# A change to a kernel

A Trainium2 kernel in Tile for eight cores. Each change is traced through the code before it is run; then its result is given, and at the end why.

## The inputs

From the reference program:

~~~python
kernel_name = 'mk_recurrent_d1_jaxref_r4_32292f'
~~~

The reference program's inputs, by name, type and shape, before any split over the cores:

~~~text
L0_attn_x: bfloat16 [1, 4096, 256]
L0_attn_ln_gamma: bfloat16 [256]
L0_attn_ln_beta: bfloat16 [256]
L0_attn_W_up: bfloat16 [256, 256]
L0_attn_b_up: bfloat16 [256]
L0_attn_conv_w: bfloat16 [128, 1, 3]
L0_attn_conv_b: bfloat16 [128]
L0_attn_W_delta: bfloat16 [128, 128]
L0_attn_b_delta: bfloat16 [128]
L0_attn_W_B: bfloat16 [128, 64]
L0_attn_W_C: bfloat16 [128, 64]
L0_attn_A_log: bfloat16 [128, 64]
L0_attn_D: bfloat16 [128]
L0_attn_W_down: bfloat16 [128, 256]
L0_attn_b_down: bfloat16 [256]
L0_ffn_gate: bfloat16 [256, 8]
L0_ffn_experts_w1: bfloat16 [8, 256, 1024]
L0_ffn_experts_w2: bfloat16 [8, 1024, 256]
L0_ffn_experts_w3: bfloat16 [8, 256, 1024]
~~~

## The kernel

This version passes the check below.

~~~python
import numpy as np
import ml_dtypes
from contextlib import ExitStack
from concourse import mybir, bass
F = mybir.dt.float32
B = mybir.dt.bfloat16
U32 = mybir.dt.uint32
A = mybir.ActivationFunctionType
O = mybir.AluOpType
ET = mybir.EngineType
G = [list(range(8))]
CAP = 160
NE = 8
BF = ml_dtypes.bfloat16
EPS = 1e-5
def input_shard_spec():
    return {"L0_attn_A_log": (("core_a", "core_b", "hbm"), None)}
def _consts():
    ident = np.eye(128)
    tri = (np.arange(128)[:, None] < np.arange(128)[None, :]).astype(np.float64)
    ones = np.ones((128, 128))
    sely = np.zeros((128, 8, 16))
    selb = np.zeros((64, 8, 128))
    for j in range(8):
        for dd in range(2):
            sely[dd * 64:(dd + 1) * 64, j, 2 * j + dd] = 1
            for q in range(4):
                selb[q * 16 + 2 * j + dd, j, dd * 64:(dd + 1) * 64] = 1
    iota = np.broadcast_to(np.arange(CAP), (128, CAP))
    c = np.concatenate([ident, tri, ones, sely.reshape(128, -1), iota], axis=1)
    return c.astype(BF), selb.reshape(64, -1).astype(BF)
def kernel(tc, ins, outs):
    nc = tc.nc
    x = ins["L0_attn_x"]
    cb_np, selb_np = _consts()
    cb_d = nc.inline_tensor(cb_np, name="cbf")
    selb_d = nc.inline_tensor(selb_np, name="selbd")
    slot = np.stack([np.arange(128), 128 + np.arange(128) % 32], axis=1)
    fconst = np.concatenate(
        [np.eye(128), np.broadcast_to(np.arange(8), (128, 8)), slot], axis=1
    ).astype(np.float32)
    cf_d = nc.inline_tensor(fconst, name="cf32")
    mask_np = np.ones((8, 128), np.float32)
    mask_np[0] = 0
    mask_d = nc.inline_tensor(mask_np, name="hmask")
    with ExitStack() as st:
        cp = st.enter_context(tc.sbuf_pool(name="cp", bufs=1))
        wp = st.enter_context(tc.sbuf_pool(name="wp", bufs=3))
        xp = st.enter_context(tc.sbuf_pool(name="xp", bufs=1))
        fst = ExitStack()
        st1 = ExitStack()
        tp = fst.enter_context(tc.sbuf_pool(name="tp", bufs=1))
        ps = st.enter_context(tc.psum_pool(name="ps", bufs=1))
        dp = st.enter_context(tc.tile_pool(name="dr", bufs=1, space=bass.MemoryType.DRAM))
        st.enter_context(tc.manual_schedule(engines={ET.Activation, ET.SP, ET.Pool, ET.DVE, ET.PE}))
        nc.scalar.preload_act_table_set("natural_log_exp_and_others")
        pid = nc.sync.partition_id()
        xt = cp.tile([128, 6, 256], B, name="xt")
        nc.vector.memset(xt[:, 1, :], 0.0)
        nc.vector.memset(xt[:, 5, :], 0.0)
        xr = x[0].rearrange("(p r q) h -> r q p h", p=4, r=8, q=128)
        xq = x[0].rearrange("(t q) h -> t q h", q=128)
        xh = x[0, 7 * 128:31 * 128].rearrange("(p r q) h -> r p q h", p=3, r=8, q=128)
        nc.sync.dma_start(out=xt[:, 0, :], in_=xr[bass.ds(pid, 1), :, 0, :].rearrange("o q h -> (o q) h"))
        nc.sync.dma_start(out=xt[0:2, 1, :], in_=xq[bass.ds((pid + 31) % 32, 1), 126:128, :].rearrange("o q h -> (o q) h"))
        nc.sync.dma_start(out=xt[:, 2:5, :], in_=xr[bass.ds(pid, 1), :, 1:4, :].rearrange("o q p h -> (o q) p h"))
        for p in range(3):
            nc.sync.dma_start(out=xt[2 * p:2 * p + 2, 5, :], in_=xh[bass.ds(pid, 1), p, 126:128, :].rearrange("o q h -> (o q) h"))
        hm = cp.tile([128, 1], F, name="hm")
        nc.sync.dma_start(out=hm[:], in_=mask_d[bass.ds(pid, 1), :].rearrange("o q -> q o"))
        wup = tp.tile([128, 2, 256], B, name="wup")
        nc.scalar.dma_start(out=wup[:], in_=ins["L0_attn_W_up"].rearrange("(k p) d -> p k d", p=128))
        gam = cp.tile([128, 2], B, name="gam")
        bet = cp.tile([128, 2], B, name="bet")
        bup = cp.tile([128, 2], B, name="bup")
        nc.scalar.dma_start(out=gam[:], in_=ins["L0_attn_ln_gamma"].rearrange("(k p) -> p k", p=128))
        nc.scalar.dma_start(out=bet[:], in_=ins["L0_attn_ln_beta"].rearrange("(k p) -> p k", p=128))
        nc.scalar.dma_start(out=bup[:], in_=ins["L0_attn_b_up"].rearrange("(k p) -> p k", p=128))
        cf = cp.tile([128, 138], F, name="cf")
        nc.gpsimd.dma_start(out=cf[:], in_=cf_d[:, :])
        identf = cf[:, 0:128]
        iota8 = cf[:, 128:136]
        slotid = cf[:, 136:138]
        vec = cp.tile([128, 6], B, name="vec")
        nc.scalar.dma_start(out=vec[:, 0:3], in_=ins["L0_attn_conv_w"].rearrange("d o k -> d (o k)"))
        for i, nm in enumerate(("L0_attn_conv_b", "L0_attn_b_delta", "L0_attn_D")):
            (nc.gpsimd if i else nc.scalar).dma_start(out=vec[:, 3 + i:4 + i], in_=ins[nm].rearrange("(p o) -> p o", o=1))
        wdl = cp.tile([128, 128], B, name="wdl")
        nc.gpsimd.dma_start(out=wdl[:], in_=ins["L0_attn_W_delta"][:, :])
        wb2 = cp.tile([128, 2, 64], B, name="wb2")
        wc2 = cp.tile([128, 2, 64], B, name="wc2")
        nc.gpsimd.dma_start(out=wb2[:, 0, :], in_=ins["L0_attn_W_B"][:, :])
        nc.gpsimd.dma_start(out=wc2[:, 0, :], in_=ins["L0_attn_W_C"][:, :])
        selbt = cp.tile([64, 8, 128], B, name="selbt")
        nc.sync.dma_start(out=selbt[:], in_=selb_d[:, :].rearrange("p (j c) -> p j c", j=8))
        cb = cp.tile([128, 3 * 128 + 128 + CAP], B, name="cb")
        nc.sync.dma_start(out=cb[:], in_=cb_d[:, :])
        ident = cb[:, 0:128]
        tri = cb[:, 128:256]
        ones = cb[:, 256:384]
        sely = cb[:, 384:512].rearrange("p (j c) -> p j c", j=8)
        iota = cb[:, 512:512 + CAP]
        gtb = cp.tile([128, 2, 8], B, name="gtb")
        nc.sync.dma_start(out=gtb[:], in_=ins["L0_ffn_gate"].rearrange("(k p) e -> p k e", p=128))
        alog = tp.tile([8, 128], B, name="alog")
        nc.sync.dma_start(out=alog[:], in_=ins["L0_attn_A_log"].rearrange("(j dd) n -> j (dd n)", dd=2))
        w1t, w3t, w2t = {}, {}, {}
        def load_w(e):
            w1t[e] = wp.tile([128, 2, 1024], B, name="w1", tag="w1")
            w3t[e] = wp.tile([128, 2, 1024], B, name="w3", tag="w3")
            w2t[e] = wp.tile([128, 8, 256], B, name="w2", tag="w2")
            nc.sync.dma_start(out=w1t[e][:], in_=ins["L0_ffn_experts_w1"][e].rearrange("(k p) i -> p k i", p=128))
            nc.sync.dma_start(out=w3t[e][:], in_=ins["L0_ffn_experts_w3"][e].rearrange("(k p) i -> p k i", p=128))
            nc.sync.dma_start(out=w2t[e][:], in_=ins["L0_ffn_experts_w2"][e].rearrange("(c p) h -> p c h", p=128))
        eps = cp.tile([128, 2], F, name="eps")
        nc.vector.memset(eps[:, 0:1], EPS)
        nc.vector.memset(eps[:, 1:2], EPS * EPS)
        for h in (wb2, wc2):
            nc.gpsimd.tensor_copy(out=h[:, 1, :], in_=h[:, 0, :])
        st6 = cp.tile([128, 6, 6], F, name="st6")
        mv = cp.tile([128, 6, 2], F, name="mv")
        lnw = cp.tile([128, 6], F, name="lnw")
        rs12 = cp.tile([128, 6], F, name="rs12")
        nb12 = cp.tile([128, 6], F, name="nb12")
        yn = tp.tile([128, 6, 256], F, name="yn")
        def ln(s0, s1):
            for t in range(s0, s1):
                nc.vector.bn_stats(out=st6[:, t, :], in_=xt[:, t, :])
            for t in range(s0, s1):
                nc.vector.bn_aggr(out=mv[:, t, :], in_=st6[:, t, :])
        def ln_act(s0, s1):
            sl = slice(s0, s1)
            nc.scalar.activation(out=lnw[:, sl], in_=mv[:, sl, 1], func=A.Ln, bias=eps[:, 1:2], scale=1.0 + EPS)
            nc.scalar.activation(out=rs12[:, sl], in_=lnw[:, sl], func=A.Exp, scale=-0.5)
        def ln_norm(s0, s1, eng):
            sl = slice(s0, s1)
            nc.vector.scalar_tensor_tensor(out=nb12[:, sl], in0=mv[:, sl, 0], scalar=-1.0, in1=rs12[:, sl], op0=O.mult, op1=O.mult)
            for t in range(s0, s1):
                eng.tensor_scalar(out=yn[:, t, :], in0=xt[:, t, :], scalar1=rs12[:, t:t + 1], scalar2=nb12[:, t:t + 1], op0=O.mult, op1=O.add)
        ln(0, 2)
        ln_act(0, 2)
        gamf = cp.tile([128, 2], F, name="gamf")
        nc.vector.tensor_copy(out=gamf[:], in_=gam[:])
        wupg = cp.tile([128, 2, 256], B, name="wupg")
        for k in range(2):
            nc.vector.tensor_scalar(out=wupg[:, k, :], in0=wup[:, k, :], scalar1=gamf[:, k:k + 1], scalar2=None, op0=O.mult)
        ln_norm(0, 2, nc.vector)
        pm = ps.tile([128, 2], F, name="pm", tag="M")
        for c in range(2):
            for k in range(2):
                nc.tensor.matmul(pm[:, c:c + 1], lhsT=wup[:, k, c * 128:(c + 1) * 128], rhs=bet[:, k:k + 1], start=k == 0, stop=k == 1)
        bias_up = cp.tile([128, 2], F, name="bias_up")
        nc.vector.tensor_tensor(out=bias_up[:], in0=pm[:], in1=bup[:], op=O.add)
        vf = cp.tile([128, 6], F, name="vf")
        nc.vector.tensor_copy(out=vf[:], in_=vec[:])
        yn32 = tp.tile([128, 2, 4, 128], F, name="yn32")
        ub = cp.tile([128, 4, 128], B, name="ub")
        yb, dlt, dud, dlt_c, dud_c = {}, [], [], {}, {}
        B2 = [cp.tile([128, 8, 128], B, name=f"B2_{p}") for p in range(4)]
        C2 = [cp.tile([128, 8, 128], B, name=f"C2_{p}") for p in range(4)]
        fr = {}
        def front_up(g, p0, n, slots, hs):
            yT = [ps.tile([128, n, 130], F, name=f"yT{k}", tag="Gp", bufs=4) for k in range(2)]
            for k in range(2):
                nc.tensor.transpose(yT[k][:, :, 0:2], yn[0:2 * n, hs, k * 128:(k + 1) * 128], identf[0:2 * n, 0:2 * n])
                for i, s in enumerate(slots):
                    nc.tensor.transpose(yT[k][:, i, 2:130], yn[:, s, k * 128:(k + 1) * 128], identf)
            ynb = cp.tile([128, 2, n, 130], B, name=f"ynb{g}")
            yb[g] = ynb
            nc.vector.tensor_copy(out=ynb[:, 0], in_=yT[0][:])
            nc.scalar.activation(out=ynb[:, 1], in_=yT[1][:], func=A.Copy)
            for k in range(2):
                nc.scalar.activation(out=yn32[:, k, p0:p0 + n], in_=yT[k][:, :, 2:130], func=A.Copy)
        def front_conv(g, p0, n):
            ynb = yb[g]
            lp = ps.tile([128, n, 130], F, name="lp", tag="Gp", bufs=4)
            for k in range(2):
                nc.tensor.matmul(lp[:], lhsT=wupg[:, k, 0:128], rhs=ynb[:, k], start=k == 0, stop=k == 1)
            lf = tp.tile([128, n, 130], F, name=f"lf{g}")
            nc.vector.tensor_scalar(out=lf[:], in0=lp[:], scalar1=bias_up[:, 0:1], scalar2=None, op0=O.add)
            if g == 0:
                nc.vector.tensor_scalar(out=lf[:, 0, 0:2], in0=lf[:, 0, 0:2], scalar1=hm[:], scalar2=None, op0=O.mult)
            c1 = tp.tile([128, n, 128], F, name=f"c1{g}")
            nc.vector.tensor_scalar(out=c1[:], in0=lf[:, :, 2:130], scalar1=vf[:, 2:3], scalar2=vf[:, 3:4], op0=O.mult, op1=O.add)
            nc.vector.scalar_tensor_tensor(out=c1[:], in0=lf[:, :, 1:129], scalar=vf[:, 1:2], in1=c1[:], op0=O.mult, op1=O.add)
            nc.vector.scalar_tensor_tensor(out=c1[:], in0=lf[:, :, 0:128], scalar=vf[:, 0:1], in1=c1[:], op0=O.mult, op1=O.add)
            eu = tp.tile([128, n, 128], F, name=f"eu{g}")
            nc.vector.tensor_scalar(out=eu[:], in0=c1[:], scalar1=-80.0, scalar2=None, op0=O.max)
            nc.scalar.activation(out=eu[:], in_=eu[:], func=A.Exp, scale=-1.0)
            nc.scalar.activation(out=eu[:], in_=eu[:], func=A.Ln, bias=1.0)
            nc.scalar.activation(out=eu[:], in_=eu[:], func=A.Exp, scale=-1.0)
            fr[g, 0] = (c1, eu)
        def front_u(g, p0, n):
            c1, eu = fr[g, 0]
            u = ub[:, p0:p0 + n, :]
            nc.vector.tensor_tensor(out=u, in0=c1[:], in1=eu[:], op=O.mult)
        def front_delta(g, p0, n):
            u = ub[:, p0:p0 + n, :]
            zd = ps.tile([128, n, 128], F, name="zd", tag="Gp", bufs=4)
            nc.tensor.matmul(zd[:], lhsT=wdl[:], rhs=u, start=True, stop=True)
            bps = ps.tile([128, n, 128], F, name="bps", tag="M2", bufs=1)
            nc.tensor.matmul(bps[:], lhsT=wb2[:].rearrange("p a b -> p (a b)"), rhs=u, start=True, stop=True)
            cps = ps.tile([128, n, 128], F, name="cps", tag="M", bufs=1)
            nc.tensor.matmul(cps[:], lhsT=wc2[:].rearrange("p a b -> p (a b)"), rhs=u, start=True, stop=True)
            az = tp.tile([128, n, 128], F, name=f"az{g}")
            nc.scalar.activation(out=az[:], in_=zd[:], func=A.Abs, bias=vf[:, 4:5])
            nc.scalar.activation(out=az[:], in_=az[:], func=A.Exp, scale=-1.0)
            nc.scalar.activation(out=az[:], in_=az[:], func=A.Ln, bias=1.0)
            dlf = tp.tile([128, n, 128], F, name=f"dlf{g}")
            nc.vector.tensor_scalar(out=dlf[:], in0=zd[:], scalar1=vf[:, 4:5], scalar2=0.0, op0=O.add, op1=O.max)
            b2l = tp.tile([128, n, 128], B, name=f"b2l{g}")
            nc.vector.tensor_copy(out=b2l[:], in_=bps[:])
            c2l = tp.tile([128, n, 128], B, name=f"c2l{g}")
            nc.scalar.activation(out=c2l[:], in_=cps[:], func=A.Copy)
            nc.vector.tensor_tensor(out=dlf[:], in0=dlf[:], in1=az[:], op=O.add)
            dul = tp.tile([128, n, 128], B, name=f"dul{g}")
            nc.vector.tensor_tensor(out=dul[:], in0=dlf[:], in1=u, op=O.mult)
            hl = tp.tile([128, 2, n, 128], B, name=f"hl{g}")
            nc.vector.tensor_copy(out=hl[:, 0], in_=dlf[:])
            nc.vector.tensor_tensor(out=hl[:, 1], in0=dlf[:], in1=hl[:, 0], op=O.subtract)
            fr[g, 1] = (b2l, c2l, dul, hl)
        exd = {}
        dus = tp.tile([16, 1, 8, 128], B, name="dus")
        for g, (p0, n) in enumerate(((0, 1), (1, 3))):
            exd[g] = (cp.tile([64, n, 8, 128], B, name=f"dlt{g}"), dp.tile([16, n, 8, 128], B, name=f"dud{g}"))
            for i in range(n):
                dlt_c[p0 + i] = (exd[g][0], i)
                dud_c[p0 + i] = (exd[g][1], i)
        def ex_outs(g, p0, n):
            return ([dus[:]] if g == 0 else []) + [exd[g][0][:], exd[g][1][:]] + [B2[p][:] for p in range(p0, p0 + n)] + [C2[p][:] for p in range(p0, p0 + n)]
        def ex_send(cc, g, p0, n):
            dl_t, du_t = exd[g]
            b2l, c2l, dul, hl = fr[g, 1]
            pat = "R (S a) q c -> S a q R c"
            S = cc.sems
            i1 = 0
            for q in range(4):
                i1 += cc.remote_dma_broadcast_einops(dl_t[16 * q:16 * q + 16], hl[:, q % 2], remote_sem=S[1], rearrange=pat)
            if g == 0:
                i2 = cc.remote_dma_broadcast_einops(dus[:], dul[:], remote_sem=S[4], rearrange=pat)
            ib, ic = [], []
            for i in range(n):
                ib.append(cc.remote_dma_broadcast_einops(B2[p0 + i][:], b2l[:, i], remote_sem=S[2 + 2 * i], repeat="R p c -> S p R c"))
                ic.append(cc.remote_dma_broadcast_einops(C2[p0 + i][:], c2l[:, i], remote_sem=S[3 + 2 * i], repeat="R p c -> S p R c"))
                if i == 0:
                    i0 = cc.remote_dma_broadcast_einops(du_t[:], dul[:], remote_sem=S[0], rearrange=pat)
            cc.wait_inc(S[0], i0, acquire=[du_t[:]])
            cc.wait_inc(S[1], i1, acquire=[dl_t[:]])
            if g == 0:
                cc.wait_inc(S[4], i2, acquire=[dus[:]])
            for i in range(n):
                cc.wait_inc(S[2 + 2 * i], ib[i], acquire=[B2[p0 + i][:]])
                cc.wait_inc(S[3 + 2 * i], ic[i], acquire=[C2[p0 + i][:]])
        with tc.collective(replica_groups=G, shared_outs=ex_outs(0, 0, 1), sems=5) as cc:
            front_up(0, 0, 1, [0], 1)
            ln(2, 4)
            front_conv(0, 0, 1)
            ln(4, 6)
            ln_act(2, 6)
            front_u(0, 0, 1)
            ln_norm(2, 6, nc.gpsimd)
            front_delta(0, 0, 1)
            ex_send(cc, 0, 0, 1)
        pa = ps.tile([128, 8], B, name="pa", tag="M")
        nc.tensor.transpose(pa[:, 0:8], alog[:], ident[0:8, 0:8])
        aneg = cp.tile([128, 8], F, name="aneg")
        nc.scalar.activation(out=aneg[:], in_=pa[:], func=A.Exp)
        nc.vector.tensor_scalar(out=aneg[:], in0=aneg[:], scalar1=-1.0, scalar2=None, op0=O.mult)
        last = cp.tile([128, 8], F, name="last")
        dub, dAs, ypsd, bs = {}, {}, {}, {}
        def load_du(p, q):
            du_t, i = dud_c[p]
            t = xp.tile([128, 2, 1024], B, name="dub", tag="dub", bufs=4)
            dub[p, q] = t
            for dd in range(2):
                src = du_t[:].rearrange("(j dd) q r c -> dd q j (r c)", dd=2)[dd:dd + 1, i, 2 * q:2 * q + 2, :]
                nc.sync.dma_start(out=t[64 * dd:64 * dd + 64], in_=src.broadcast_to((64, 2, 1024)))
        def ex(s):
            p, j = divmod(s, 8)
            dl_t, i = dlt_c[p]
            dA = xp.tile([128, 1024], F, name="dA", tag="dA", bufs=7)
            dAs[s] = dA
            dls = [ps.tile([128, 512], F, name=f"dl{hh}", tag="dl" if hh == 0 else "M2") for hh in range(2)]
            for hh in range(2):
                nc.tensor.matmul(dls[hh][:], lhsT=selbt[32 * hh:32 * hh + 32, j, :], rhs=dl_t[32 * hh:32 * hh + 32, i, 4 * hh:4 * hh + 4, :],
                                 start=True, stop=True, tile_position=(32 * hh, 0))
            for hh in range(2):
                nc.scalar.activation(out=dA[:, hh * 512:(hh + 1) * 512], in_=dls[hh][:], func=A.Exp, scale=aneg[:, j:j + 1])
        def bstep(s):
            p, j = divmod(s, 8)
            b = xp.tile([128, 1024], B, name="b", tag="b", bufs=4)
            bs[s] = b
            if s < 2:
                for hh in range(2):
                    t = ps.tile([128, 512], F, name=f"dup{hh}", tag="Y" if hh else "M")
                    nc.tensor.matmul(t[:], lhsT=selbt[0:16, j, :], rhs=dus[:, 0, 4 * hh:4 * hh + 4, :], start=True, stop=True)
                    nc.vector.tensor_tensor(out=b[:, 512 * hh:512 * hh + 512], in0=B2[p][:, 4 * hh:4 * hh + 4, :].rearrange("p a b -> p (a b)"), in1=t[:], op=O.mult)
                return
            nc.gpsimd.tensor_tensor(out=b[:], in0=B2[p][:].rearrange("p a b -> p (a b)"), in1=dub[p, j // 2][:, j % 2, :], op=O.mult)
        hs, chs = {}, {}
        def hstep(s):
            p, j = divmod(s, 8)
            h = xp.tile([128, 1024], B, name="h", tag="h", bufs=3)
            hs[s] = h
            nc.vector.tensor_tensor_scan(out=h[:], data0=dAs[s][:], data1=bs[s][:], initial=0.0 if p == 0 else last[:, j:j + 1], op0=O.mult, op1=O.add)
        def chstep(s):
            p, j = divmod(s, 8)
            h = hs[s]
            if p < 3:
                nc.vector.tensor_copy(out=last[:, j:j + 1], in_=h[:, 1023:1024])
            ch = xp.tile([128, 1024], B, name="ch", tag="ch", bufs=3)
            chs[s] = ch
            eng = nc.gpsimd if s % 2 == 1 and s < 30 else nc.vector
            eng.tensor_tensor(out=ch[:], in0=C2[p][:].rearrange("p a b -> p (a b)"), in1=h[:], op=O.mult)
        def ystep(s):
            p, j = divmod(s, 8)
            if j == 0:
                ypsd[p] = ps.tile([128, 512], F, name="yps", tag="Y", bufs=1)
            for hh in range(2):
                nc.tensor.matmul(ypsd[p][32 * hh:32 * hh + 16, :], lhsT=sely[:, j, :], rhs=chs[s][:, hh * 512:(hh + 1) * 512],
                                 start=j == 0, stop=j == 7, tile_position=(0, 32 * hh))
        nex, nb, nl = [0], [0], [1]
        ysb, yT_in = {}, {}
        def yevac(p):
            y = xp.tile([16, 8, 128], B, name="ysb", tag="ysb", bufs=1)
            for hh in range(2):
                nc.vector.tensor_copy(out=y[:, 4 * hh:4 * hh + 4, :], in_=ypsd[p][32 * hh:32 * hh + 16, :].rearrange("p (a b) -> p a b", a=4))
            ysb[p] = y
        def LD(k=1):
            for _ in range(k):
                if nl[0] < 16:
                    load_du(nl[0] // 4, nl[0] % 4)
                    nl[0] += 1
        def E(k=1):
            for _ in range(k):
                if nex[0] < 32:
                    ex(nex[0])
                    nex[0] += 1
        def bpre(k):
            while nb[0] < min(32, k):
                bstep(nb[0])
                nb[0] += 1
        def slot(s, nE=0, units=(), mid=None, b=3):
            bpre(min(s + b, max(nb[0], s + b)))
            if s >= 10 and s % 8 == 2:
                yevac(s // 8 - 1)
            if s < 32:
                hstep(s)
            for e, i in units:
                unit_mm(e, i)
            if 0 <= s - 2 < 32:
                ystep(s - 2)
            E(nE)
            if 0 <= s - 1 < 32:
                chstep(s - 1)
            for e, i in units:
                unit_hid(e, i)
            if mid:
                mid()
            if s >= 10 and s % 8 == 2:
                send_y(s // 8 - 1)
            if s % 2 == 1 and s > 2:
                LD()
        def send_y(p):
            yr = cp.tile([128, 128], B, name=f"yr{p}")
            with tc.collective(replica_groups=G, shared_outs=[yr[:]], sems=1) as cc:
                i = cc.remote_dma_broadcast_einops(yr[:], ysb[p][:], remote_sem=cc.sems[0], rearrange="R a S c -> S (R a) c")
                cc.wait_inc(cc.sems[0], i, acquire=[yr[:]])
            yT_in[p] = yr
        load_w(0)
        LD(3)
        c1x = tc.collective(replica_groups=G, shared_outs=ex_outs(1, 1, 3), sems=8)
        cc1 = st1.enter_context(c1x)
        front_up(1, 1, 3, [2, 3, 4], 5)
        E(1)
        bpre(1)
        E(1)
        def mid0():
            front_conv(1, 1, 3)
            bpre(2)
        slot(0, 0, (), mid0, b=1)
        slot(1, 1, b=2)
        front_u(1, 1, 3)
        gtf = cp.tile([128, 2, 8], F, name="gtf")
        nc.vector.tensor_copy(out=gtf[:], in_=gtb[:])
        lnv = cp.tile([128, 6], F, name="lnv")
        rstd1 = cp.tile([128, 6], F, name="rstd1")
        std2 = cp.tile([128, 6], F, name="std2")
        nc.scalar.activation(out=lnv[:], in_=mv[:, :, 1], func=A.Ln, bias=eps[:, 0:1])
        nc.scalar.activation(out=rstd1[:], in_=lnv[:], func=A.Exp, scale=-0.5)
        nc.scalar.activation(out=std2[:], in_=lnw[:], func=A.Exp, scale=0.5)
        nc.vector.tensor_tensor(out=std2[:], in0=std2[:], in1=rstd1[:], op=O.mult)
        TS = [0, 2, 3, 4]
        lg = ps.tile([128, 4, 8], F, name="lg", tag="M")
        for p in range(4):
            for k in range(2):
                nc.tensor.matmul(lg[:, p, :], lhsT=yn32[:, k, p], rhs=gtf[:, k, :], start=k == 0, stop=k == 1)
        L = cp.tile([128, 4, 8], F, name="L")
        for p in range(4):
            nc.vector.tensor_scalar(out=L[:, p, :], in0=lg[:, p, :], scalar1=std2[:, TS[p]:TS[p] + 1], scalar2=None, op0=O.mult)
        m8 = cp.tile([128, 4, 8], F, name="m8")
        ix = cp.tile([128, 4, 8], U32, name="ix")
        for p in range(4):
            nc.vector.max(out=m8[:, p, :], in_=L[:, p, :])
            nc.vector.max_index(out=ix[:, p, :], in_max=m8[:, p, :], in_values=L[:, p, :])
        ixf = cp.tile([128, 4, 2], F, name="ixf")
        nc.vector.tensor_copy(out=ixf[:], in_=ix[:, :, 0:2])
        oh = [cp.tile([128, 4, 8], F, name=f"oh{i}") for i in range(2)]
        i8b = iota8.unsqueeze(1).broadcast_to((128, 4, 8))
        for i in range(2):
            nc.vector.tensor_tensor(out=oh[i][:], in0=i8b, in1=ixf[:, :, i:i + 1].broadcast_to((128, 4, 8)), op=O.is_equal)
        sel = cp.tile([128, 4, 8], B, name="sel")
        nc.vector.tensor_tensor(out=sel[:], in0=oh[0][:], in1=oh[1][:], op=O.add)
        dm = cp.tile([128, 4], F, name="dm")
        nc.vector.tensor_tensor(out=dm[:], in0=m8[:, :, 1], in1=m8[:, :, 0], op=O.subtract)
        w12 = cp.tile([128, 2, 4], F, name="w12")
        e2 = cp.tile([128, 4], F, name="e2")
        nc.scalar.activation(out=e2[:], in_=dm[:], func=A.Exp)
        nc.vector.tensor_scalar(out=w12[:, 0, :], in0=e2[:], scalar1=1.0, scalar2=None, op0=O.add)
        nc.vector.reciprocal(out=w12[:, 0, :], in_=w12[:, 0, :])
        nc.vector.tensor_tensor(out=w12[:, 1, :], in0=e2[:], in1=w12[:, 0, :], op=O.mult)
        for i in range(2):
            nc.vector.tensor_tensor(out=oh[i][:], in0=oh[i][:], in1=w12[:, i, :].unsqueeze(2).broadcast_to((128, 4, 8)), op=O.mult)
        tokw = cp.tile([128, 4, 8], F, name="tokw")
        nc.vector.tensor_tensor(out=tokw[:], in0=oh[0][:], in1=oh[1][:], op=O.add)
        slot(2, 1, b=3)
        front_delta(1, 1, 3)
        E(1)
        bpre(6)
        ex_send(cc1, 1, 1, 3)
        st1.close()
        slot(3, 2)
        pp = ps.tile([128, 4, 8], F, name="pp", tag="M")
        for p in range(4):
            for p2 in range(p + 1):
                nc.tensor.matmul(pp[:, p, :], lhsT=tri if p2 == p else ones, rhs=sel[:, p2, :], start=p2 == 0, stop=p2 == p)
        pos = cp.tile([128, 4, 8], F, name="pos")
        nc.vector.scalar_tensor_tensor(out=pos[:], in0=pp[:], scalar=1.0, in1=sel[:], op0=O.add, op1=O.mult)
        nc.vector.tensor_scalar(out=pos[:], in0=pos[:], scalar1=-1.0, scalar2=None, op0=O.add)
        posd = dp.tile([32, 128], B, name="posd")
        ptp = ps.tile([32, 128], F, name="ptp", tag="M")
        nc.tensor.transpose(ptp[:], pos[:].rearrange("p a b -> p (a b)"), identf)
        ptb = cp.tile([32, 128], B, name="ptb")
        nc.vector.tensor_copy(out=ptb[:], in_=ptp[:])
        nc.scalar.dma_start(out=posd[:], in_=ptb[:])
        nb1 = cp.tile([128, 6], F, name="nb1")
        nc.vector.scalar_tensor_tensor(out=nb1[:], in0=mv[:, :, 0], scalar=-1.0, in1=rstd1[:], op0=O.mult, op1=O.mult)
        xnb = cp.tile([128, 4, 256], B, name="xnb")
        for p in range(4):
            s = TS[p]
            nc.vector.tensor_scalar(out=xnb[:, p, :], in0=xt[:, s, :], scalar1=rstd1[:, s:s + 1], scalar2=nb1[:, s:s + 1], op0=O.mult, op1=O.add)
        tokwb = cp.tile([128, 4, 8], B, name="tokwb")
        nc.vector.tensor_copy(out=tokwb[:], in_=tokw[:])
        sr = cp.tile([128, 4, 128], B, name="sr")
        us = cp.tile([128, 4, 128], B, name="us")
        def right():
            rp = ps.tile([128, 4, 128], F, name="rp", tag="Gp", bufs=4)
            for g, (a, b) in enumerate(((0, 1), (1, 4))):
                for k in range(2):
                    nc.tensor.matmul(rp[:, a:b, :], lhsT=wupg[:, k, 128:256], rhs=yb[g][:, k, :, 2:130], start=k == 0, stop=k == 1)
            nc.scalar.activation(out=sr[:], in_=rp[:], func=A.Silu, bias=bias_up[:, 1:2])
            nc.vector.scalar_tensor_tensor(out=us[:], in0=ub[:], scalar=vf[:, 5:6], in1=sr[:], op0=O.mult, op1=O.mult)
        fst.close()
        sp = st.enter_context(tc.sbuf_pool(name="sp", bufs=1, reuse_waits="tile"))
        PT = sp.tile([128, NE, 2, 4, 128], B, name="PT")
        eo = sp.tile([128, NE, 2, 256], B, name="eo")
        wsf = cp.tile([128, NE, 2], F, name="wsf")
        xg, hid = {}, {}
        UN = [(0, 1, 2), (3, 4, 5), (6, 7)]
        def gather(e):
            P = sp.tile([128, 4, CAP], B, name="P", tag="P", bufs=2)
            for p in range(4):
                nc.vector.tensor_scalar(out=P[:, p, :], in0=iota, scalar1=pos[:, p, e:e + 1], scalar2=None, op0=O.is_equal)
            xgp = ps.tile([128, 2, CAP], F, name="xgp", tag="Gp", bufs=4)
            for hk in range(2):
                for p in range(4):
                    nc.tensor.matmul(xgp[:, hk, :], lhsT=xnb[:, p, hk * 128:(hk + 1) * 128], rhs=P[:, p, :], start=p == 0, stop=p == 3)
            xg[e] = sp.tile([128, 2, CAP], B, name="xg", tag="xg", bufs=2)
            nc.scalar.activation(out=xg[e][:], in_=xgp[:], func=A.Copy)
            wsp = ps.tile([128, 2], F, name="wsp", tag="M")
            for p in range(4):
                nc.tensor.matmul(wsp[:, 0:1], lhsT=P[:, p, 0:128], rhs=tokwb[:, p, e:e + 1], start=p == 0, stop=p == 3)
            for p in range(4):
                for c in range(4):
                    nc.tensor.matmul(wsp[32 * c:32 * c + 32, 1:2], lhsT=P[:, p, 128:160], rhs=tokwb[:, p, e:e + 1], start=p == 0, stop=p == 3, tile_position=(0, 32 * c))
            nc.vector.tensor_copy(out=wsf[:, e, :], in_=wsp[:])
            hid[e] = sp.tile([128, 8, CAP], B, name="hid", tag="hid", bufs=2)
        upd = {}
        def unit_mm(e, i):
            ics = UN[i]
            n = len(ics)
            gp = ps.tile([128, 3, CAP], F, name="gp", tag="Gp", bufs=4)
            up = ps.tile([128, 3, CAP], F, name="up", tag="Gp", bufs=4)
            for dst, w in ((gp, w1t[e]), (up, w3t[e])):
                for a, ic in enumerate(ics):
                    for k in range(2):
                        nc.tensor.matmul(dst[:, a, :], lhsT=w[:, k, ic * 128:(ic + 1) * 128], rhs=xg[e][:, k, :], start=k == 0, stop=k == 1)
            sg = sp.tile([128, 3, CAP], B, name="sg", tag="sg", bufs=2)
            nc.scalar.activation(out=sg[:, 0:n], in_=gp[:, 0:n], func=A.Silu)
            upd[e, i] = (sg, up)
        def unit_hid(e, i):
            ics = UN[i]
            n = len(ics)
            sg, up = upd.pop((e, i))
            nc.vector.tensor_tensor(out=hid[e][:, ics[0]:ics[0] + n, :], in0=sg[:, 0:n], in1=up[:, 0:n], op=O.mult)
        def down(e):
            ep = ps.tile([128, 256], F, name="ep", tag="M")
            for ic in range(8):
                nc.tensor.matmul(ep[:], lhsT=hid[e][:, ic, 0:128], rhs=w2t[e][:, ic, :], start=ic == 0, stop=ic == 7)
            nc.scalar.activation(out=eo[:, e, 0, :], in_=ep[:], func=A.Copy, scale=wsf[:, e, 0:1])
            ep2 = ps.tile([128, 256], F, name="ep2", tag="M")
            for h in range(2):
                for c in range(4):
                    nc.tensor.matmul(ep2[32 * c:32 * c + 32, :], lhsT=hid[e][:, 4 * h + c, 128:160], rhs=w2t[e][:, 4 * h + c, :], start=h == 0, stop=h == 1, tile_position=(0, 32 * c))
            nc.scalar.activation(out=eo[:, e, 1, :], in_=ep2[:], func=A.Copy, scale=wsf[:, e, 1:2])
        def mkPT(e):
            for b in range(2):
                nc.vector.tensor_scalar(out=PT[:, e, b], in0=posB[:, :, e, :], scalar1=slotid[:, b:b + 1], scalar2=None, op0=O.is_equal)
        gb = sp.tile([128, 4, 256], B, name="gb")
        base = sp.tile([128, 4, 256], F, name="base")
        def mkbase():
            bb = bdn[:].unsqueeze(1).broadcast_to((128, 4, 256))
            nc.gpsimd.tensor_tensor(out=base[:], in0=xnb[:], in1=bb, op=O.add)
        def combine(p2):
            fp = ps.tile([128, 2, 256], F, name="fp", tag="Gp", bufs=4)
            sl = slice(2 * p2, 2 * p2 + 2)
            for i in range(2):
                p = 2 * p2 + i
                for e in range(NE):
                    for b in range(2):
                        nc.tensor.matmul(fp[:, i, :], lhsT=PT[:, e, b, p, :], rhs=eo[:, e, b, :],
                                         start=(e == 0 and b == 0), stop=(e == NE - 1 and b == 1))
            nc.scalar.activation(out=gb[:, sl, :], in_=fp[:], func=A.Silu)
            nc.gpsimd.tensor_tensor(out=base[:, sl], in0=base[:, sl], in1=gb[:, sl], op=O.mult)
            for p in (2 * p2, 2 * p2 + 1):
                nc.gpsimd.tensor_tensor(out=base[:, p], in0=base[:, p], in1=xt[:, TS[p], :], op=O.add)
        def final(p):
            gt = sp.tile([128, 128], B, name="gt", tag="gt", bufs=2)
            nc.vector.tensor_tensor(out=gt[:], in0=yT_in[p][:], in1=sr[:, p], op=O.mult)
            nc.vector.tensor_tensor(out=gt[:], in0=gt[:], in1=us[:, p], op=O.add)
            op = ps.tile([128, 256], F, name="op", tag="M")
            nc.tensor.matmul(op[:], lhsT=gt[:], rhs=wdn[:], start=True, stop=True)
            of = sp.tile([128, 256], F, name="of", tag="of", bufs=2)
            nc.vector.tensor_tensor(out=of[:], in0=op[:], in1=gb[:, p, :], op=O.mult)
            ob = sp.tile([128, 256], B, name="ob", tag="ob", bufs=2)
            nc.vector.tensor_tensor(out=ob[:], in0=of[:], in1=base[:, p, :], op=O.add)
            ev = sp.tile([128, 8, 256], B, name="ev", tag="ev", bufs=2)
            with tc.collective(replica_groups=G, shared_outs=[ev[:]], sems=1) as cc:
                i = cc.remote_dma_broadcast_einops(ev[:], ob[:], remote_sem=cc.sems[0], repeat="R p c -> S p R c")
                cc.wait_inc(cc.sems[0], i, acquire=[ev[:]])
            nc.sync.dma_start(out=outs[0][0].rearrange("(p r q) h -> p q r h", p=4, r=8)[p], in_=ev[:])
        load_w(1)
        posB = sp.tile([128, 4, 8, 128], B, name="posB")
        nc.sync.dma_start(out=posB[:], in_=posd[:].rearrange("(o p e) c -> o p e c", o=1, p=4).broadcast_to((128, 4, 8, 128)))
        load_w(2)
        wdn = cp.tile([128, 256], B, name="wdn")
        nc.sync.dma_start(out=wdn[:], in_=ins["L0_attn_W_down"][:, :])
        bdn = cp.tile([128, 256], B, name="bdn")
        nc.sync.dma_start(out=bdn[:], in_=ins["L0_attn_b_down"].rearrange("(o h) -> o h", o=1).broadcast_to((128, 256)))
        gather(0)
        gather(1)
        def seq(*fs):
            def run():
                for f in fs:
                    f()
            return run
        def W(s0, e0, f=None):
            slot(s0, 0, ((e0, 0), (e0, 1)), f)
            slot(s0 + 1, 0, ((e0, 2), (e0 + 1, 0)))
            slot(s0 + 2, 0, ((e0 + 1, 1), (e0 + 1, 2)))
        def dn(e):
            def run():
                down(e)
                if e + 3 < NE:
                    load_w(e + 3)
            return run
        def ga(e):
            return lambda: gather(e)
        def pt(*es):
            return lambda: [mkPT(e) for e in es]
        E(1)
        right()
        W(4, 0)
        slot(7, 2, (), dn(0))
        slot(8, 2, (), seq(dn(1), ga(2)))
        slot(9, 2, (), seq(ga(3), pt(0)))
        slot(10, 1, (), pt(1))
        W(11, 2)
        slot(14, 3, (), seq(dn(2), ga(4)))
        slot(15, 2, (), seq(dn(3), ga(5)))
        slot(16, 1, (), pt(2, 3))
        W(17, 4)
        slot(20, 3, (), seq(dn(4), ga(6)))
        slot(21, 2, (), seq(dn(5), ga(7)))
        slot(22, 2, (), pt(4, 5))
        W(23, 6, mkbase)
        slot(26, 2, (), seq(dn(6), pt(6)))
        slot(27, 2, (), seq(dn(7), pt(7)))
        slot(28, 0, (), lambda: combine(0))
        slot(29, 0, (), lambda: combine(1))
        slot(30, 0, (), lambda: final(0))
        slot(31, 0, (), lambda: final(1))
        slot(32)
        final(2)
        slot(33)
        yevac(3)
        send_y(3)
        final(3)
~~~

## The check

Each version is built for the chip and then run in the instruction-level simulator with its race detector on. The run must end, and the outputs must be finite and agree with the reference within bounds. A version can fail by a data race, a semaphore race, a deadlock, NaN or inf, wrong values, a read of memory that it has not written, or a refusal by the build. The simulator fills memory that was never written with NaN and refuses most reads of bytes that still belong to an earlier tile. Tile gives a tile its slot at its first write; tiles of one tag take their slots in the order in which the code first writes them, while other ready work may be reordered; a deadlock over slots is found when the kernel is built.

## Change 1, to the kernel above

~~~diff
--- before.py
+++ after.py
@@ -176,6 +176,9 @@
             lp = ps.tile([128, n, 130], F, name="lp", tag="Gp", bufs=4)
             for k in range(2):
                 nc.tensor.matmul(lp[:], lhsT=wupg[:, k, 0:128], rhs=ynb[:, k], start=k == 0, stop=k == 1)
+            fr[g, 3] = lp
+        def front_conv2(g, p0, n):
+            lp = fr[g, 3]
             lf = tp.tile([128, n, 130], F, name=f"lf{g}")
             nc.vector.tensor_scalar(out=lf[:], in0=lp[:], scalar1=bias_up[:, 0:1], scalar2=None, op0=O.add)
             if g == 0:
@@ -198,10 +201,14 @@
             u = ub[:, p0:p0 + n, :]
             zd = ps.tile([128, n, 128], F, name="zd", tag="Gp", bufs=4)
             nc.tensor.matmul(zd[:], lhsT=wdl[:], rhs=u, start=True, stop=True)
-            bps = ps.tile([128, n, 128], F, name="bps", tag="M2", bufs=1)
+            bps = ps.tile([128, n, 128], F, name="bps", tag="Gp", bufs=4)
             nc.tensor.matmul(bps[:], lhsT=wb2[:].rearrange("p a b -> p (a b)"), rhs=u, start=True, stop=True)
-            cps = ps.tile([128, n, 128], F, name="cps", tag="M", bufs=1)
+            cps = ps.tile([128, n, 128], F, name="cps", tag="Gp", bufs=4)
             nc.tensor.matmul(cps[:], lhsT=wc2[:].rearrange("p a b -> p (a b)"), rhs=u, start=True, stop=True)
+            fr[g, 2] = (zd, bps, cps)
+        def front_delta2(g, p0, n):
+            u = ub[:, p0:p0 + n, :]
+            zd, bps, cps = fr[g, 2]
             az = tp.tile([128, n, 128], F, name=f"az{g}")
             nc.scalar.activation(out=az[:], in_=zd[:], func=A.Abs, bias=vf[:, 4:5])
             nc.scalar.activation(out=az[:], in_=az[:], func=A.Exp, scale=-1.0)
@@ -255,11 +262,13 @@
             front_up(0, 0, 1, [0], 1)
             ln(2, 4)
             front_conv(0, 0, 1)
+            front_conv2(0, 0, 1)
             ln(4, 6)
             ln_act(2, 6)
             front_u(0, 0, 1)
             ln_norm(2, 6, nc.gpsimd)
             front_delta(0, 0, 1)
+            front_delta2(0, 0, 1)
             ex_send(cc, 0, 0, 1)
         pa = ps.tile([128, 8], B, name="pa", tag="M")
         nc.tensor.transpose(pa[:, 0:8], alog[:], ident[0:8, 0:8])
@@ -310,7 +319,7 @@
                 nc.vector.tensor_copy(out=last[:, j:j + 1], in_=h[:, 1023:1024])
             ch = xp.tile([128, 1024], B, name="ch", tag="ch", bufs=3)
             chs[s] = ch
-            eng = nc.gpsimd if s % 2 == 1 and s < 30 else nc.vector
+            eng = nc.gpsimd if s % 2 == 0 and 2 < s < 28 else nc.vector
             eng.tensor_tensor(out=ch[:], in0=C2[p][:].rearrange("p a b -> p (a b)"), in1=h[:], op=O.mult)
         def ystep(s):
             p, j = divmod(s, 8)
@@ -324,7 +333,7 @@
         def yevac(p):
             y = xp.tile([16, 8, 128], B, name="ysb", tag="ysb", bufs=1)
             for hh in range(2):
-                nc.vector.tensor_copy(out=y[:, 4 * hh:4 * hh + 4, :], in_=ypsd[p][32 * hh:32 * hh + 16, :].rearrange("p (a b) -> p a b", a=4))
+                nc.scalar.activation(out=y[:, 4 * hh:4 * hh + 4, :], in_=ypsd[p][32 * hh:32 * hh + 16, :].rearrange("p (a b) -> p a b", a=4), func=A.Copy)
             ysb[p] = y
         def LD(k=1):
             for _ in range(k):
@@ -340,25 +349,26 @@
             while nb[0] < min(32, k):
                 bstep(nb[0])
                 nb[0] += 1
-        def slot(s, nE=0, units=(), mid=None, b=3):
-            bpre(min(s + b, max(nb[0], s + b)))
-            if s >= 10 and s % 8 == 2:
-                yevac(s // 8 - 1)
+        def slot(s, nE=0, units=(), pe=(), mid=(), b=3):
+            bpre(s + b)
             if s < 32:
                 hstep(s)
             for e, i in units:
                 unit_mm(e, i)
-            if 0 <= s - 2 < 32:
-                ystep(s - 2)
+            if 0 <= s - 3 < 32:
+                if 11 <= s < 35 and s % 8 == 3:
+                    yevac(s // 8 - 1)
+                    send_y(s // 8 - 1)
+                ystep(s - 3)
             E(nE)
+            for f in pe:
+                f()
             if 0 <= s - 1 < 32:
                 chstep(s - 1)
             for e, i in units:
                 unit_hid(e, i)
-            if mid:
-                mid()
-            if s >= 10 and s % 8 == 2:
-                send_y(s // 8 - 1)
+            for f in mid:
+                f()
             if s % 2 == 1 and s > 2:
                 LD()
         def send_y(p):
@@ -369,32 +379,33 @@
             yT_in[p] = yr
         load_w(0)
         LD(3)
-        c1x = tc.collective(replica_groups=G, shared_outs=ex_outs(1, 1, 3), sems=8)
-        cc1 = st1.enter_context(c1x)
+        load_w(1)
+        load_w(2)
+        TS = [0, 2, 3, 4]
+        cc1 = st1.enter_context(tc.collective(replica_groups=G, shared_outs=ex_outs(1, 1, 3), sems=8))
         front_up(1, 1, 3, [2, 3, 4], 5)
         E(1)
         bpre(1)
-        E(1)
-        def mid0():
-            front_conv(1, 1, 3)
-            bpre(2)
-        slot(0, 0, (), mid0, b=1)
-        slot(1, 1, b=2)
-        front_u(1, 1, 3)
         gtf = cp.tile([128, 2, 8], F, name="gtf")
         nc.vector.tensor_copy(out=gtf[:], in_=gtb[:])
+        front_conv(1, 1, 3)
+        lg = ps.tile([128, 4, 8], F, name="lg", tag="M")
+        for p in range(4):
+            for k in range(2):
+                nc.tensor.matmul(lg[:, p, :], lhsT=yn32[:, k, p], rhs=gtf[:, k, :], start=k == 0, stop=k == 1)
+        E(1)
+        slot(0, 0, mid=(lambda: front_conv2(1, 1, 3), lambda: bpre(2)), b=1)
         lnv = cp.tile([128, 6], F, name="lnv")
         rstd1 = cp.tile([128, 6], F, name="rstd1")
         std2 = cp.tile([128, 6], F, name="std2")
         nc.scalar.activation(out=lnv[:], in_=mv[:, :, 1], func=A.Ln, bias=eps[:, 0:1])
         nc.scalar.activation(out=rstd1[:], in_=lnv[:], func=A.Exp, scale=-0.5)
         nc.scalar.activation(out=std2[:], in_=lnw[:], func=A.Exp, scale=0.5)
+        E(1)
+        slot(1, 0, b=2)
+        front_u(1, 1, 3)
+        front_delta(1, 1, 3)
         nc.vector.tensor_tensor(out=std2[:], in0=std2[:], in1=rstd1[:], op=O.mult)
-        TS = [0, 2, 3, 4]
-        lg = ps.tile([128, 4, 8], F, name="lg", tag="M")
-        for p in range(4):
-            for k in range(2):
-                nc.tensor.matmul(lg[:, p, :], lhsT=yn32[:, k, p], rhs=gtf[:, k, :], start=k == 0, stop=k == 1)
         L = cp.tile([128, 4, 8], F, name="L")
         for p in range(4):
             nc.vector.tensor_scalar(out=L[:, p, :], in0=lg[:, p, :], scalar1=std2[:, TS[p]:TS[p] + 1], scalar2=None, op0=O.mult)
@@ -416,6 +427,16 @@
         w12 = cp.tile([128, 2, 4], F, name="w12")
         e2 = cp.tile([128, 4], F, name="e2")
         nc.scalar.activation(out=e2[:], in_=dm[:], func=A.Exp)
+        pp = ps.tile([128, 4, 8], F, name="pp", tag="M")
+        for p in range(4):
+            for p2 in range(p + 1):
+                nc.tensor.matmul(pp[:, p, :], lhsT=tri if p2 == p else ones, rhs=sel[:, p2, :], start=p2 == 0, stop=p2 == p)
+        E(1)
+        slot(2, 0, b=3)
+        front_delta2(1, 1, 3)
+        bpre(7)
+        ex_send(cc1, 1, 1, 3)
+        st1.close()
         nc.vector.tensor_scalar(out=w12[:, 0, :], in0=e2[:], scalar1=1.0, scalar2=None, op0=O.add)
         nc.vector.reciprocal(out=w12[:, 0, :], in_=w12[:, 0, :])
         nc.vector.tensor_tensor(out=w12[:, 1, :], in0=e2[:], in1=w12[:, 0, :], op=O.mult)
@@ -423,26 +444,11 @@
             nc.vector.tensor_tensor(out=oh[i][:], in0=oh[i][:], in1=w12[:, i, :].unsqueeze(2).broadcast_to((128, 4, 8)), op=O.mult)
         tokw = cp.tile([128, 4, 8], F, name="tokw")
         nc.vector.tensor_tensor(out=tokw[:], in0=oh[0][:], in1=oh[1][:], op=O.add)
-        slot(2, 1, b=3)
-        front_delta(1, 1, 3)
-        E(1)
-        bpre(6)
-        ex_send(cc1, 1, 1, 3)
-        st1.close()
-        slot(3, 2)
-        pp = ps.tile([128, 4, 8], F, name="pp", tag="M")
-        for p in range(4):
-            for p2 in range(p + 1):
-                nc.tensor.matmul(pp[:, p, :], lhsT=tri if p2 == p else ones, rhs=sel[:, p2, :], start=p2 == 0, stop=p2 == p)
         pos = cp.tile([128, 4, 8], F, name="pos")
         nc.vector.scalar_tensor_tensor(out=pos[:], in0=pp[:], scalar=1.0, in1=sel[:], op0=O.add, op1=O.mult)
         nc.vector.tensor_scalar(out=pos[:], in0=pos[:], scalar1=-1.0, scalar2=None, op0=O.add)
-        posd = dp.tile([32, 128], B, name="posd")
-        ptp = ps.tile([32, 128], F, name="ptp", tag="M")
-        nc.tensor.transpose(ptp[:], pos[:].rearrange("p a b -> p (a b)"), identf)
-        ptb = cp.tile([32, 128], B, name="ptb")
-        nc.vector.tensor_copy(out=ptb[:], in_=ptp[:])
-        nc.scalar.dma_start(out=posd[:], in_=ptb[:])
+        E(1)
+        slot(3, 1)
         nb1 = cp.tile([128, 6], F, name="nb1")
         nc.vector.scalar_tensor_tensor(out=nb1[:], in0=mv[:, :, 0], scalar=-1.0, in1=rstd1[:], op0=O.mult, op1=O.mult)
         xnb = cp.tile([128, 4, 256], B, name="xnb")
@@ -451,6 +457,11 @@
             nc.vector.tensor_scalar(out=xnb[:, p, :], in0=xt[:, s, :], scalar1=rstd1[:, s:s + 1], scalar2=nb1[:, s:s + 1], op0=O.mult, op1=O.add)
         tokwb = cp.tile([128, 4, 8], B, name="tokwb")
         nc.vector.tensor_copy(out=tokwb[:], in_=tokw[:])
+        posd = dp.tile([32, 128], B, name="posd")
+        ptp = ps.tile([32, 128], F, name="ptp", tag="M")
+        nc.tensor.transpose(ptp[:], pos[:].rearrange("p a b -> p (a b)"), identf)
+        ptb = cp.tile([32, 128], B, name="ptb")
+        nc.vector.tensor_copy(out=ptb[:], in_=ptp[:])
         sr = cp.tile([128, 4, 128], B, name="sr")
         us = cp.tile([128, 4, 128], B, name="us")
         def right():
@@ -459,6 +470,7 @@
                 for k in range(2):
                     nc.tensor.matmul(rp[:, a:b, :], lhsT=wupg[:, k, 128:256], rhs=yb[g][:, k, :, 2:130], start=k == 0, stop=k == 1)
             nc.scalar.activation(out=sr[:], in_=rp[:], func=A.Silu, bias=bias_up[:, 1:2])
+        def mkus():
             nc.vector.scalar_tensor_tensor(out=us[:], in0=ub[:], scalar=vf[:, 5:6], in1=sr[:], op0=O.mult, op1=O.mult)
         fst.close()
         sp = st.enter_context(tc.sbuf_pool(name="sp", bufs=1, reuse_waits="tile"))
@@ -467,10 +479,14 @@
         wsf = cp.tile([128, NE, 2], F, name="wsf")
         xg, hid = {}, {}
         UN = [(0, 1, 2), (3, 4, 5), (6, 7)]
-        def gather(e):
+        Pd = {}
+        def mkP(e):
             P = sp.tile([128, 4, CAP], B, name="P", tag="P", bufs=2)
             for p in range(4):
                 nc.vector.tensor_scalar(out=P[:, p, :], in0=iota, scalar1=pos[:, p, e:e + 1], scalar2=None, op0=O.is_equal)
+            Pd[e] = P
+        def gather(e):
+            P = Pd[e]
             xgp = ps.tile([128, 2, CAP], F, name="xgp", tag="Gp", bufs=4)
             for hk in range(2):
                 for p in range(4):
@@ -483,7 +499,7 @@
             for p in range(4):
                 for c in range(4):
                     nc.tensor.matmul(wsp[32 * c:32 * c + 32, 1:2], lhsT=P[:, p, 128:160], rhs=tokwb[:, p, e:e + 1], start=p == 0, stop=p == 3, tile_position=(0, 32 * c))
-            nc.vector.tensor_copy(out=wsf[:, e, :], in_=wsp[:])
+            nc.scalar.activation(out=wsf[:, e, :], in_=wsp[:], func=A.Copy)
             hid[e] = sp.tile([128, 8, CAP], B, name="hid", tag="hid", bufs=2)
         upd = {}
         def unit_mm(e, i):
@@ -549,23 +565,15 @@
                 i = cc.remote_dma_broadcast_einops(ev[:], ob[:], remote_sem=cc.sems[0], repeat="R p c -> S p R c")
                 cc.wait_inc(cc.sems[0], i, acquire=[ev[:]])
             nc.sync.dma_start(out=outs[0][0].rearrange("(p r q) h -> p q r h", p=4, r=8)[p], in_=ev[:])
-        load_w(1)
-        posB = sp.tile([128, 4, 8, 128], B, name="posB")
-        nc.sync.dma_start(out=posB[:], in_=posd[:].rearrange("(o p e) c -> o p e c", o=1, p=4).broadcast_to((128, 4, 8, 128)))
-        load_w(2)
         wdn = cp.tile([128, 256], B, name="wdn")
         nc.sync.dma_start(out=wdn[:], in_=ins["L0_attn_W_down"][:, :])
         bdn = cp.tile([128, 256], B, name="bdn")
         nc.sync.dma_start(out=bdn[:], in_=ins["L0_attn_b_down"].rearrange("(o h) -> o h", o=1).broadcast_to((128, 256)))
-        gather(0)
-        gather(1)
-        def seq(*fs):
-            def run():
-                for f in fs:
-                    f()
-            return run
-        def W(s0, e0, f=None):
-            slot(s0, 0, ((e0, 0), (e0, 1)), f)
+        nc.scalar.dma_start(out=posd[:], in_=ptb[:])
+        posB = sp.tile([128, 4, 8, 128], B, name="posB")
+        nc.sync.dma_start(out=posB[:], in_=posd[:].rearrange("(o p e) c -> o p e c", o=1, p=4).broadcast_to((128, 4, 8, 128)))
+        def W(s0, e0, pe=(), mid=()):
+            slot(s0, 0, ((e0, 0), (e0, 1)), pe=pe, mid=mid)
             slot(s0 + 1, 0, ((e0, 2), (e0 + 1, 0)))
             slot(s0 + 2, 0, ((e0 + 1, 1), (e0 + 1, 2)))
         def dn(e):
@@ -576,33 +584,36 @@
             return run
         def ga(e):
             return lambda: gather(e)
+        def mp(*es):
+            return lambda: [mkP(e) for e in es]
         def pt(*es):
             return lambda: [mkPT(e) for e in es]
-        E(1)
-        right()
-        W(4, 0)
-        slot(7, 2, (), dn(0))
-        slot(8, 2, (), seq(dn(1), ga(2)))
-        slot(9, 2, (), seq(ga(3), pt(0)))
-        slot(10, 1, (), pt(1))
+        mkP(0)
+        mkP(1)
+        slot(4, 3, pe=(ga(0), ga(1)))
+        W(5, 0, pe=(right,), mid=(mkus,))
+        slot(8, 3, pe=(dn(0),), mid=(mp(2),))
+        slot(9, 2, pe=(dn(1), ga(2)), mid=(mp(3), pt(0)))
+        slot(10, 2, pe=(ga(3),), mid=(pt(1),))
         W(11, 2)
-        slot(14, 3, (), seq(dn(2), ga(4)))
-        slot(15, 2, (), seq(dn(3), ga(5)))
-        slot(16, 1, (), pt(2, 3))
+        slot(14, 2, pe=(dn(2),), mid=(mp(4),))
+        slot(15, 2, pe=(dn(3), ga(4)), mid=(mp(5), pt(2)))
+        slot(16, 3, pe=(ga(5),), mid=(pt(3),))
         W(17, 4)
-        slot(20, 3, (), seq(dn(4), ga(6)))
-        slot(21, 2, (), seq(dn(5), ga(7)))
-        slot(22, 2, (), pt(4, 5))
-        W(23, 6, mkbase)
-        slot(26, 2, (), seq(dn(6), pt(6)))
-        slot(27, 2, (), seq(dn(7), pt(7)))
-        slot(28, 0, (), lambda: combine(0))
-        slot(29, 0, (), lambda: combine(1))
-        slot(30, 0, (), lambda: final(0))
-        slot(31, 0, (), lambda: final(1))
+        slot(20, 2, pe=(dn(4),), mid=(mp(6),))
+        slot(21, 2, pe=(dn(5), ga(6)), mid=(mp(7), pt(4)))
+        slot(22, 2, pe=(ga(7),), mid=(pt(5),))
+        W(23, 6, mid=(mkbase,))
+        slot(26, 2, pe=(dn(6),), mid=(pt(6),))
+        slot(27, 1, pe=(dn(7),), mid=(pt(7),))
+        slot(28, pe=(lambda: combine(0),))
+        slot(29, pe=(lambda: combine(1),))
+        slot(30, mid=(lambda: final(0),))
+        slot(31, mid=(lambda: final(1),))
         slot(32)
-        final(2)
         slot(33)
+        slot(34)
         yevac(3)
         send_y(3)
+        final(2)
         final(3)
~~~

### Trace

1. The hunks in order, with what each one touches.
 - `front_conv` is split: `lp` (tag `Gp`) is kept in `fr[g, 3]`, and `front_conv2` reads it.
 - `front_delta` is split: `bps` and `cps` move from tags `M2` and `M` to `Gp`, and `front_delta2` reads them.
 - Group 0 calls both halves back to back.
 - `chstep` uses GpSimd for even s with 2 < s < 28, and `yevac` moves to ScalarE.
 - `slot` gains `pe` and `mid` lists. `ystep` lags by 3, and `yevac`/`send_y` come at s = 11, 19, 27.
 - `load_w(1)` and `load_w(2)` move earlier. `lg` (tag `M`) moves before slot 0, and `front_delta`, `pp` and the E calls are moved.
 - `posd`, `ptp` and the `posd` DMAs are reordered, and `right` is split into `right` and `mkus`.
 - `gather` is split into `mkP` and `gather`, and `wsf` is copied by ScalarE.
 - The slot schedule at the end is rewritten.

2. PSUM banks. The tags are `Gp` (4), `M`, `M2`, `dl` and `Y` (one each from `bufs=1`), eight in all, which fills the 8 banks that the Trainium skill gives per partition. `bps`/`cps` in `Gp` with n = 3 take 3·128·4 = 1536 bytes, under 2 KiB. No bank is added.

3. Rule for slots here. `tc.manual_schedule` names Activation, SP, Pool, DVE and PE, so each engine keeps the code's order. A tile's first write is then safe only if the last access of the tile whose slot it takes stands earlier in the code, or later on a queue that can reach it.

4. dA, 7 slots. The E calls give nex = 3 before slot 1, 4 before slot 2 and 5 before slot 3, then 6 after slot 3 and 9 after slot 4. ex(8) reuses dA(1), read by hstep(1). Slots 5 to 7 need ex 5..7, which are present, and hstep(8) needs ex(8), also present. In the middle, slot 16 takes nex to 23, and ex(22) reuses dA(15), read in slot 15. Slot 27 ends at 32. The counts hold.

5. `b` and `dub`, 4 slots each. `bpre(7)` after slot 2 emits b5 and b6, which reuse b1 and b2; hstep(1) and hstep(2) are already issued. nl = k loads in slot 2k−5 and reuses nl = k−4, whose last reader b(2k−7) is emitted by then. nl = 15 loads in slot 25, and b30 comes in slot 28. This closes.

6. `ch`, 3 slots, with `ystep` lagging by 3. In slot s, `ystep(s - 3)` precedes `chstep(s - 1)`, which reuses ch(s−4), read in slot s−1. `h` is reused by hstep(s) after chstep(s−3), emitted in slot s−2. No inversion.

7. Tag `Y`. yps[0] is first written in slot 3, after the two `dup1` tiles. Slot 11 runs `yevac(0)` before `ystep(8)`; ystep(7) ran in slot 10. Slots 19 and 27 follow the same pattern, and the last `yevac(3)` follows slot 34's ystep(31). ScalarE may read PSUM. Closed.

8. Tag `M`, one slot, walked in code order.
 - `pm` is written and read, then `pa` is written and read by the Exp into `aneg`.
 - `bpre(1)` runs bstep(0): `t` for hh = 0 has `tag="Y" if hh else "M"`, and the DVE multiply into `b` reads it. It is released.
 - `lg = ps.tile([128, 4, 8], F, name="lg", tag="M")` is then written by eight matmuls, ahead of slot 0. lg now owns the only M slot.
 - `slot(0, 0, mid=(lambda: front_conv2(1, 1, 3), lambda: bpre(2)), b=1)` follows. `bpre(s + b)` is bpre(1) with nb = 1, so it does nothing. In `mid`, `bpre(2)` runs bstep(1).
 - bstep(1) has s < 2, so it allocates `dup0` in tag `M` and issues `nc.tensor.matmul(t[:], ...)` into it.

9. Does lg have its last reader before that matmul? The reader is `nc.vector.tensor_scalar(out=L[:, p, :], in0=lg[:, p, :], ...)`. It stands after slot 0, after slot 1, and after `front_u` and `front_delta`. No line between the lg matmuls and bstep(1) reads lg.

10. The wait cycle. PE's `dup0` matmul waits for lg's release. lg's release needs the four L instructions on DVE. In DVE's order they come after bstep(1)'s `nc.vector.tensor_tensor(out=b[...], in1=t[:])`, and that multiply waits for the `dup0` matmul. hstep(1), also ahead of L on DVE, needs the same b(1). So PE waits for DVE and DVE waits for PE.

11. Could another queue break it? The `M` tag has one buffer, so no second slot serves `dup0`. L needs only lg and std2, so a scheduler free to reorder DVE might place it first, but all five engines are held to the code's order. In the old code lg was created after `slot(1, ...)`, with L following before any other M tile, so the nesting was proper. The move breaks it.

12. Remaining places.
 - `pp` holds M from before slot 2 until `pos`; between them bsteps 3 to 6 run on GpSimd and write no M tile, so that is safe.
 - zd, bps and cps hold three `Gp` slots over slot 2, which uses no `Gp`.
 - In slot 5 `right` takes a fifth `Gp` tile beside gp, up, gp, up. The first gp is read by the Silu issued before, so a slot comes free.
 - P, 2 slots: mkP(2) follows ga(0) and mkP(3) follows ga(1).
 - `posd` is written by the scalar queue from `ptb` before the sync read in code, a dependency Tile tracks.

13. Weighing. The one fault found is the circular wait over tag `M` between lg and bstep(1)'s `dup0`. It needs no particular timing and follows from the printed order, and it would be met at the build's slot allocation before any data is computed. Nothing else traced here fails earlier. The forecast is a deadlock; the remaining doubt is whether the builder reorders DVE despite the manual schedule.

Verdict before the run: it deadlocks (chance of passing: 5 in 100).

### Result

The version deadlocked.

~~~text
concourse.bass_interp.DeadlockException: Deadlock detected!
Tile dup0_384 (needed by I-385, InstMatmult from kernel.py::305) is waiting for a slot of tag 'M' of pool 'ps' (bufs=1); all of that tag's slots are held by lg_354.
If the tiles on a line above must be live at the same time, raise bufs= for their tag or give some of them another tag.
Core 0, ins I-386, InstTensorTensor from kernel.py::306 deadlocked waiting for instruction I-385, InstMatmult from kernel.py::305 to complete in instruction I-386
Core 0, ins I-388, InstMatmult from kernel.py::305 deadlocked waiting for instruction I-385, InstMatmult from kernel.py::305 to start in instruction I-388
Core 0, ins I-389, InstTensorTensor from kernel.py::306 deadlocked waiting for instruction I-388, InstMatmult from kernel.py::305 to complete in instruction I-389
Core 0, ins I-389, InstTensorTensor from kernel.py::306 deadlocked waiting for instruction I-386, InstTensorTensor from kernel.py::306 to start in instruction I-389
Core 0, ins I-399, InstMatmult from kernel.py::294 deadlocked waiting for instruction I-388, InstMatmult from kernel.py::305 to start in instruction I-399
Core 0, ins I-400, InstMatmult from kernel.py::294 deadlocked waiting for instruction I-399, InstMatmult from kernel.py::294 to start in instruction I-400
Core 0, ins I-401, InstActivation from kernel.py::297 deadlocked waiting for instruction I-399, InstMatmult from kernel.py::294 to complete in instruction I-401
Core 0, ins I-402, InstActivation from kernel.py::297 deadlocked waiting for instruction I-400, InstMatmult from kernel.py::294 to complete in instruction I-402
Core 0, ins I-402, InstActivation from kernel.py::297 deadlocked waiting for instruction I-401, InstActivation from kernel.py::297 to start in instruction I-402
Core 0, ins I-404, InstTensorTensor from kernel.py::308 deadlocked waiting for instruction I-386, InstTensorTen
~~~

## Trying a fix

Steps 8 to 10 already found this fault. The message's `lg_354`, holding the only slot of tag `M`, is their `lg`; `dup0_384` with I-385 is bstep(1)'s first matmul. I-386 is the DVE multiply behind it, which stands ahead of the `L` reads. A repair must let bstep(1) finish with `M` before `lg` is written.

~~~diff
--- before.py
+++ after.py
@@ -390,10 +390,10 @@
         nc.vector.tensor_copy(out=gtf[:], in_=gtb[:])
         front_conv(1, 1, 3)
+        E(1)
+        slot(0, 0, mid=(lambda: front_conv2(1, 1, 3), lambda: bpre(2)), b=1)
         lg = ps.tile([128, 4, 8], F, name="lg", tag="M")
         for p in range(4):
             for k in range(2):
                 nc.tensor.matmul(lg[:, p, :], lhsT=yn32[:, k, p], rhs=gtf[:, k, :], start=k == 0, stop=k == 1)
-        E(1)
-        slot(0, 0, mid=(lambda: front_conv2(1, 1, 3), lambda: bpre(2)), b=1)
         lnv = cp.tile([128, 6], F, name="lnv")
         rstd1 = cp.tile([128, 6], F, name="rstd1")
~~~

Both dup0 tiles are now read before `lg` takes `M`. Slot 1 only adds b2 on GpSimd, and `front_delta` uses `Gp`, so `L` frees `lg` before `pp` is written. No bank is added. The counts for `dA`, `b`, `ch`, `P` and `Gp` hold on recount. The remaining risk is a fault in the rewritten tail or in the collectives that the early deadlock hid, which is less likely than a pass. Chance of passing: 85 in 100.

The patched version passed the check.

The run confirms that the patched order passes the check, though it was not run on a chip. The patch cures the fault and gives up the `lg` matmuls' place ahead of slot 0. "A repair must" is too strong: another tag for `lg`, such as `Gp`, is another place to mend, not run. "Slot 1 only adds b2 on GpSimd" is false: it also issues hstep(1) and chstep(0), neither taking `M`.

## Why change 1 failed

A slot of a tag is given on only when the last access of its holder is done. With one slot, a new tile therefore waits for the holder's last reader. Under `tc.manual_schedule(...)` that reader cannot pass the work ahead of it on its engine. Before the change, `lg` was made after slot 1 and `L` followed before any other `M` tile, which kept these lines safe.

On a chip. The build stops while the instructions are being ordered, so no program exists and nothing reaches a chip.

The trace in hindsight. The forecast before the first run was right, and for the cause the message prints. Steps 8 to 10 decided it, by walking tag `M` in code order and then finding the loop between PE and DVE.

Recounted and found to hold: nex = 3, 4, 5, 6, 9, then 23 at slot 16 and 32 at slot 27; the `dub` load k in slot 2k−5; b30 in slot 28; eight banks; 1536 bytes.

Step 13's doubt, whether the builder reorders DVE, is settled here: `L` was not issued ahead of the stuck multiply. Step 12 named no second fault, and the patched version, which leaves all those places as they were, passed.

To carry over. When a tile's producer is moved earlier under a one-slot tag with engines held to code order, list every allocation of that tag, including those inside helpers and callbacks, between the new first write and the last read; any one of them closes a cycle if its first write, or an instruction that waits for that write directly or through other engines, stands ahead of that last read on the last read's engine or is otherwise needed by it.
